# Transformer block with two half-step gated FFNs around grouped-query attention

A Trainium2 kernel in raw Bass, and a series of changes to it. Each change is traced through the code, then its result is given.

Two gated feed-forward passes, `p` 0 and 1, each loop over `STEPS` = 7 slices of 256 hidden units, with grouped-query attention between them. Most steps replace eight block products by the seven of `SEVEN`: Pool mixes weight blocks into `s1` to `s4`, and DVE mixes tokens into `t1` to `t4`. The fp32 operands of the main products are each split into a high part copied by Act and a low remainder subtracted by Pool or DVE, and PE sums three matmuls into one of eight PSUM banks. The programs of the engines are static and meet only through counting semaphores: `full` and `evac` for each bank, `ffn_hi` and `ffn_lo` counted by position in `SPLITS`, `fac_hi` and `fac_lo` by position in `SCALES`, and `d_hi_done` and `d_done` by `gate_nth`. SP loads the weights, and `wait_for_room` holds an FFN weight load until the step before has read its raw region.

## The inputs

The reference program's inputs, by name, type and shape:

~~~text
L0_attn_x: float32 [2, 512, 512]
L0_attn_Wq: float32 [4096, 512]
L0_attn_Wk: float32 [1024, 512]
L0_attn_Wv: float32 [1024, 512]
L0_attn_Wo: float32 [512, 4096]
L0_attn_q_norm_w: float32 [128]
L0_attn_k_norm_w: float32 [128]
L0_ffn_gate_w: float32 [1792, 512]
L0_ffn_gate_su: float32 [1792, 4]
L0_ffn_gate_sv: float32 [4, 512]
L0_ffn_up_w: float32 [1792, 512]
L0_ffn_up_su: float32 [1792, 4]
L0_ffn_up_sv: float32 [4, 512]
L0_ffn_down_w: float32 [512, 1792]
L0_ffn_down_su: float32 [512, 4]
L0_ffn_down_sv: float32 [4, 1792]
~~~

## The kernel

This version passes the check below. Parts that the changes do not touch are left out, as marked.

~~~python
import itertools
from collections import namedtuple
from contextlib import ExitStack
import numpy as np
import concourse.bass as bass
from concourse import mybir
F32, F32R, I32 = mybir.dt.float32, mybir.dt.float32r, mybir.dt.int32
ALU = mybir.AluOpType
ACT = mybir.ActivationFunctionType
AX = mybir.AxisListType
P = 128
BANKS = 8
B, S, DM = 2, 512, 512
KC = DM // P
TB = S // P
H, HKV, HD = 32, 8, 128
G = H // HKV
QW = G * HD
QKW = QW + HD
QKVW = QKW + HD
FI = 1792
R = 4
CH = 2
STACK = 2 * 4 * R
STEPS = FI // P // CH
KINDS = ("gu0", "gu1", "down")
NK = len(KINDS)
LN_EPS, RMS_EPS = 1e-5, 1e-6
MASKED = -1e30
NEWTONS = 3
ROOT_MAGIC = 1597463007.0
SLOPE0 = 2 ** -(2 ** -(np.log2(H) - 3))
assert abs(SLOPE0 ** G - 0.5) < 1e-12
COLS = dict(gu0=2 * DM, gu1=2 * DM, down=CH * DM)
START = dict(gu0=0, gu1=2 * DM, down=4 * DM)
FFN_W = 4 * DM + CH * DM
BLOCK = 2 * 2 * P
assert FFN_W == KC * QKVW and G * DM <= FFN_W
SEVEN = {1: ("a11", "b11", "y"), 2: ("a12", "b21", "x"), 6: ("s2", "t2", "y"), 5: ("s1", "t1", "z"),
         7: ("s3", "t3", "y"), 4: ("a22", "t4", "y"), 3: ("s4", "b22", "z")}
Y_BANKS, Z_BANKS = range(0, 2), range(2, 4)
PLAIN = (0, STEPS - 1), (0,)
A = ("a11", "a12", "a21", "a22")
MIXES = ("t1", "t2", "t3", "t4")
GATED = ((0, 0), (1, 1), (1, 0), (0, 1))
UNITS = HKV * B * TB
LEAD = 4
CHUNKS = KC + 2
AHEAD = CHUNKS - KC
Result = namedtuple("Result", "bank nth")
def build(nc, scaled, x, ffn_w, ffn_fac, ffn_fix, factor_lo, w_qkv, w_o, norm_w, out):
# ... lines 52 to 54 left out
    with ExitStack() as ctx:
        def sb(name, shape, dt=F32, stack=ctx):
            return stack.enter_context(nc.sbuf_tensor(name, [P, *shape], dt))
        def semaphore(name):
            return ctx.enter_context(nc.semaphore(name))
        full = [semaphore(f"full{i}") for i in range(BANKS)]
        evac = [semaphore(f"evac{i}") for i in range(BANKS)]
        banks = [ctx.enter_context(nc.psum_tensor(f"bank{i}", [P, 512], F32)) for i in range(BANKS)]
        x_in = [semaphore(f"x_in{t}") for t in range(B * TB)]
        fix_in, norm_in, x_out = semaphore("fix_in"), semaphore("norm_in"), semaphore("x_out")
        w_in = {k: semaphore(f"w_in_{k}") for k in (*KINDS, "qkv", "o")}
        w_out = {k: semaphore(f"w_out_{k}") for k in KINDS}
        fac_in = {k: semaphore(f"fac_in_{k}") for k in KINDS}
        fix_hi, fac_hi, ffn_hi, qkv_hi, o_hi = (semaphore(f"{n}_hi") for n in ("fix", "fac", "ffn", "qkv", "o"))
        xn_hi, d_hi_done, kT_hi_done, qT_hi_done, probT_hi_done, oT_hi_done = (
            semaphore(f"{n}_hi_done") for n in ("xn", "d", "kT", "qT", "probT", "oT"))
        rows_copied, v_hi_done, exp_done, prob_done = (semaphore(n) for n in ("rows_copied", "v_hi_done", "exp_done", "prob_done"))
        fix_lo, fac_lo, ffn_lo, qkv_lo, o_lo = (semaphore(f"{n}_lo") for n in ("fix", "fac", "ffn", "qkv", "o"))
        xn_pool_done = semaphore("xn_pool_done")
        squares_done, rows_normed, bias_done, q_scale_done, ident_done, zeroed = (
            semaphore(n) for n in ("squares_done", "rows_normed", "bias_done", "q_scale_done", "ident_done", "zeroed"))
        weights_mixed, whole_done = semaphore("weights_mixed"), semaphore("whole_done")
        mix_done, mix_hi_done, mix_lo_done, silu_done, product_done = (
            semaphore(n) for n in ("mix_done", "mix_hi_done", "mix_lo_done", "silu_done", "product_done"))
        xn_done, d_done, sums_done, root_done, ln_root_done, inverse_done, own = (
            semaphore(n) for n in ("xn_done", "d_done", "sums_done", "root_done", "ln_root_done", "inverse_done", "own"))
# ... lines 81 to 86 left out
        ROOTS = 2 * (G + 1)
# ... lines 88 to 96 left out
        LEFT, RIGHT = lo_rows[:, 0:1], lo_rows[:, 1:2]
# ... lines 98 to 143 left out
        def unit(n):
            g, bi = divmod(n, B * TB)
            return g, *divmod(bi, TB)
        def seven(p, s):
            return s not in PLAIN[p]
        def gate_nth(p, s, c, b):
            return (p * STEPS + s) * CH * B + (GATED.index((c, b)) if seven(p, s) else b * CH + c)
        SCALES = [(0, kind) for kind in KINDS] + [(1, kind) for kind in KINDS] + [(2, "gu0"), (2, "gu1")]
        for s in range(2, STEPS - 1):
            SCALES += [(s + 1, "gu0"), (s + 1, "gu1"), (s, "down")]
        SCALES.append((STEPS - 1, "down"))
        SPLITS = []
        for p in range(2):
            SPLITS += [(p, 0, block) for block in (*A, "d0", "d1")] + [(p, 1, "a11"), (p, 1, "a12")]
            for s in range(1, STEPS):
                downs = [(p, s, "d0"), (p, s, "d1")]
                if not seven(p, s):
                    SPLITS += downs
                    continue
                SPLITS += [(p, s, block) for block in ("a22", "s2", "s1", "s3", "s4")]
                after = [(p, s + 1, "a11"), (p, s + 1, "a12")] if s + 1 < STEPS else []
                SPLITS += downs + after if s == 1 else after + downs
                if after and not seven(p, s + 1):
                    SPLITS += [(p, s + 1, "a21"), (p, s + 1, "a22")]
        def split_nth(p, s, block):
            return SPLITS.index((p, s, block))
        def kind_of(block):
            return "down" if block[0] == "d" else "gu0" if block in ("a11", "a12") else "gu1"
        def place(p, block):
            raw, h, l = room[p]
            mixed, mixed_h, mixed_l, _ = more[p]
            if block[0] in "ad":
                at = ("a11", "a12", "a21", "a22", "d0", "d1").index(block)
                return tuple(t[:, at * BLOCK:(at + 1) * BLOCK] for t in (raw, h, l))
            m = int(block[1]) - 1
            if block == "s3":
                return mixed[:, m, :], *place(p, "a21")[1:]
            at = ("s1", "s2", "s4").index(block)
            return mixed[:, m, :], mixed_h[:, at, :], mixed_l[:, at, :]
        def sevens(p, s):
            return sum(seven(*at) for at in itertools.product(range(2), range(STEPS)) if at <= (p, s))
        def xn_nth(L, b, t):
            return (L * B + b) * TB + t
        XN_DVE = [(L, b, t) for L, b in ((0, 0), (0, 1), (1, 0), (1, 1), (2, 1)) for t in range(TB)]
        XN_POOL = [(2, 0, t) for t in range(TB)]
        LN_ORDER = [(0, 0, 0), (0, 1, 0), (1, 0, 0), (1, 1, 0), (2, 0, 0), (2, 1, 0)]
        MIX_ORDER = (0, 2, 1, 3)
# ... lines 191 to 197 left out
        def tensor_program():
            made, taken, rotation = [0] * BANKS, [0] * BANKS, [range(BANKS)]
            def result(*key, bank=None):
# ... lines 201 to 207 left out
                return r, banks[r.bank]
            def matmul3(bank, left, right, first, last, more=False):
                (lh, ll), (rh, rl) = left, right
                pe.matmul(bank, lh, rh, start=first, stop=False, skip_group_check=more)
                pe.matmul(bank, lh, rl, start=False, stop=False, skip_group_check=more)
                return pe.matmul(bank, ll, rh, start=False, stop=last, skip_group_check=more)
            def scale_weights(s, kind):
                pe.wait_ge(fac_lo, SCALES.index((s, kind)) + 1)
                if s == 0:
                    pe.wait_ge(fix_lo, 2 if kind == "down" else 1)
                for half in range(2):
                    r, bank = result("scale", s, kind, half)
                    if kind == "down":
                        last = pe.matmul(bank[:, :], fac_all[kind][:, half * P:(half + 1) * P], fix_all[:, DM:2 * DM],
                                         start=True, stop=True)
                    else:
                        for n in range(KC // 2):
                            k = half * (KC // 2) + n
                            last = pe.matmul(bank[:, n * 2 * P:(n + 1) * 2 * P], fix_all[:, k * P:(k + 1) * P], fac_all[kind][:, :],
                                             start=True, stop=True, skip_group_check=True)
                    last.then_inc(full[r.bank], 1)
# ... lines 229 to 238 left out
            def gate_up(p, s, c, b, halves=(0, 1)):
                _, w_h, w_l = room[p]
                pe.wait_ge(ffn_lo, split_nth(p, s, A[2 * c + 1]) + 1)
                turned = results["xn", 2 * p, b, TB - 1]
                pe.wait_ge(evac[turned.bank], turned.nth)
                for half in halves:
                    r, bank = result("gate_up", p, s, c, b, half)
                    for k in range(KC):
                        w = START[KINDS[c]] + (2 * k + half) * P
                        w = slice(w, w + P)
                        tokens = slice(b * S, (b + 1) * S)
                        last = matmul3(bank[:, :], (w_h[:, w], w_l[:, w]), (xnT_hi[:, k, tokens], xnT_lo[:, k, tokens]),
                                       k == 0, k == KC - 1)
                    last.then_inc(full[r.bank], 1)
            def down(p, s, b, blocks=range(TB)):
                _, w_h, w_l = room[p]
                _, _, d_hi, d_lo = gated[p]
                pe.wait_ge(ffn_lo, split_nth(p, s, "d1") + 1)
                pe.wait_ge(d_done, max(gate_nth(p, s, c, b) for c in range(CH)) + 1)
                for t in blocks:
                    r, bank = result("down", p, s, b, t)
                    tokens = slice(t * P, (t + 1) * P)
                    for c in range(CH):
                        w = START["down"] + c * DM
                        w = slice(w, w + DM)
                        last = matmul3(bank[:, :], (d_hi[:, c, b, tokens], d_lo[:, c, b, tokens]), (w_h[:, w], w_l[:, w]),
                                       c == 0, c == CH - 1)
                    last.then_inc(full[r.bank], 1)
            def product(p, s, m):
                block, tokens, sum_in = SEVEN[m]
                _, w_h, w_l = place(p, block)
                pe.wait_ge(ffn_lo, split_nth(p, s, block) + 1)
                if tokens in MIXES:
                    at = MIXES.index(tokens)
# ... lines 273 to 296 left out
            def ffn_second(p):
                product(p, 1, 1)
                product(p, 1, 2)
                down(p, 0, 1)
                if p == 0:
                    scale_weights(1, "down")
                product(p, 1, 5)
                product(p, 1, 6)
                product(p, 1, 7)
                if p == 0:
                    scale_weights(2, "gu0")
                product(p, 1, 4)
                if p == 0:
                    scale_weights(2, "gu1")
                product(p, 1, 3)
# ... lines 312 to 453 left out
        def scalar_program():
            def load_first():
# ... lines 456 to 458 left out
                act.dma_start(fac_raw["gu0"], ffn_fac[0, 0]).then_inc(fac_in["gu0"], 16)
            def stack_factors(s, kind):
                act.wait_ge(fac_in[kind], 16 * (s + 1))
                if s:
                    r = results["scale", s - 1, kind, 1]
                    act.wait_ge(full[r.bank], r.nth)
                act.activation(fac[kind], fac_raw[kind], ACT.Copy, scale=LEFT if kind == "down" else RIGHT).then_inc(fac_hi, 1)
            def split(p, s, *blocks):
                for block in blocks:
                    raw, h, _ = place(p, block)
                    kind = kind_of(block)
                    if block[0] == "s":
                        act.wait_ge(weights_mixed, 4 * sevens(p, s) - 4 + int(block[1]))
                    elif p == 0:
                        r = results["scale", s, kind, (0 if block in ("a11", "a21", "d0") else 1)]
                        act.wait_ge(evac[r.bank], r.nth)
                    else:
                        act.wait_ge(w_in[kind], 16 * (STEPS + s + 1))
                    r = None
                    if s == 0:
                        r = results["kv", UNITS - 1] if p else None
                    elif kind == "down" and block[0] == "d":
                        r = results["down", p, s - 1, 1, TB - 1]
                    elif seven(p, s - 1):
                        m = next(m for m, (a, _, _) in SEVEN.items() if a == ("s3" if block == "a21" else block))
                        r = results["product", p, s - 1, m, 1]
                    elif block not in ("s1", "s2", "s4"):
                        r = results["gate_up", p, s - 1, 0 if kind == "gu0" else 1, 1, 1]
                    if r:
                        act.wait_ge(full[r.bank], r.nth)
                    act.copy(h, raw).then_inc(ffn_hi, 1)
            def turn_normed(L, b, blocks=range(TB)):
                for t in blocks:
                    r = results["xn", L, b, t]
                    cols = slice(b * S + t * P, b * S + (t + 1) * P)
                    act.wait_ge(full[r.bank], r.nth)
                    turned = banks[r.bank][:, :].rearrange("p (k c) -> p k c", k=KC)
                    if b and L != 1:
                        act.copy(whole[b][:, :, t * P:(t + 1) * P], turned)
                    act.copy(xnT_hi[:, :, cols], turned).then_inc(xn_hi, 1)
            def gate_up(p, s, c, b):
                silu, d, d_hi, d_lo = gated[p]
                gate, up = (results["gate_up", p, s, c, b, half] for half in range(2))
                act.wait_ge(full[gate.bank], gate.nth)
                act.activation(silu[:, c, :], banks[gate.bank][:, :], ACT.Silu).then_inc(evac[gate.bank], 1)
                act.wait_ge(evac[up.bank], up.nth)
                act.copy(d_hi[:, c, b, :], d[:, c, :]).then_inc(d_hi_done, 1)
            def partial_sum(p, s, m, half):
                r = results["product", p, s, m, half]
                act.wait_ge(full[r.bank], r.nth)
                act.copy(more[p][3][:, (1, 6, 7).index(m), half, :], banks[r.bank][:, :]).then_inc(evac[r.bank], 1)
            def silu_of(p, s, c, b):
                silu, _, _, _ = gated[p]
                at = GATED.index((c, b))
                if (c, b) == (1, 0):
                    r = results["product", p, s, 4, 0]
                    act.wait_ge(full[r.bank], r.nth)
                    act.activation(silu[:, at % 2, :], banks[r.bank][:, :], ACT.Silu).then_inc(evac[r.bank], 1)
                else:
                    r = results["product", p, s, {0: 2, 1: 5, 3: 3}[at], 0]
                    act.wait_ge(evac[r.bank], r.nth)
                    act.activation(silu[:, at % 2, :], silu[:, at % 2, :], ACT.Silu).then_inc(silu_done, 1)
            def product_hi(p, s, c, b):
                _, d, d_hi, _ = gated[p]
                at = GATED.index((c, b))
                if (c, b) == (1, 0):
                    r = results["product", p, s, 4, 1]
                    act.wait_ge(evac[r.bank], r.nth)
                else:
                    act.wait_ge(product_done, 3 * sevens(p, s) - 2 + min(at, 2))
                act.copy(d_hi[:, c, b, :], d[:, at % 2, :]).then_inc(d_hi_done, 1)
            def mix_hi(p, *ats):
                for at in ats:
                    act.wait_ge(mix_done, p * len(MIXES) + MIX_ORDER.index(at) + 1)
                    act.copy(mixes[p][0][:, at, :, :], mixed_tokens(at)).then_inc(mix_hi_done, 1)
            def ffn_first(p):
                gate_up(p, 0, 0, 0)
                gate_up(p, 0, 1, 0)
                turn_normed(2 * p, 1)
                if p == 0:
                    for kind in KINDS:
                        stack_factors(1, kind)
                gate_up(p, 0, 0, 1)
                split(p, 1, "a11", "a12")
                gate_up(p, 0, 1, 1)
                mix_hi(p, 0, 1)
            def ffn_second(p):
                partial_sum(p, 1, 1, 0)
                partial_sum(p, 1, 1, 1)
                split(p, 1, "a22", "s2")
                silu_of(p, 1, 0, 0)
                product_hi(p, 1, 0, 0)
                split(p, 1, "s1")
                mix_hi(p, 2, 3)
                split(p, 1, "s3", "s4", "d0", "d1")
                if p == 0:
                    stack_factors(2, "gu0")
                    stack_factors(2, "gu1")
                partial_sum(p, 1, 6, 0)
                partial_sum(p, 1, 6, 1)
                partial_sum(p, 1, 7, 0)
                silu_of(p, 1, 1, 1)
                partial_sum(p, 1, 7, 1)
                silu_of(p, 1, 1, 0)
                product_hi(p, 1, 1, 1)
                split(p, 2, "a11")
                product_hi(p, 1, 1, 0)
                split(p, 2, "a12")
            def ffn_step(p, s):
                after = s + 1 < STEPS
                silu_of(p, s - 1, 0, 1)
                partial_sum(p, s, 1, 0)
                product_hi(p, s - 1, 0, 1)
                partial_sum(p, s, 1, 1)
                split(p, s, "a22", "s2", "s1", "s3", "s4")
                if p == 0:
                    stack_factors(s + 1, "gu0")
                if after:
                    split(p, s + 1, "a11")
                silu_of(p, s, 0, 0)
                if after:
                    split(p, s + 1, "a12")
                if p == 0:
                    stack_factors(s + 1, "gu1")
                partial_sum(p, s, 6, 0)
                product_hi(p, s, 0, 0)
                partial_sum(p, s, 6, 1)
                if p == 0:
                    stack_factors(s, "down")
                split(p, s, "d0", "d1")
                partial_sum(p, s, 7, 0)
                silu_of(p, s, 1, 1)
                partial_sum(p, s, 7, 1)
                silu_of(p, s, 1, 0)
                product_hi(p, s, 1, 1)
                product_hi(p, s, 1, 0)
                if after and not seven(p, s + 1):
                    split(p, s + 1, "a21", "a22")
            def ffn_last(p):
                if p == 0:
                    silu_of(p, STEPS - 2, 0, 1)
                    product_hi(p, STEPS - 2, 0, 1)
                    stack_factors(STEPS - 1, "down")
                    gate_up(p, STEPS - 1, 0, 0)
                    split(p, STEPS - 1, "d0", "d1")
                    split_qkv(0, range(KC))
                    gate_up(p, STEPS - 1, 1, 0)
                    gate_up(p, STEPS - 1, 0, 1)
                    gate_up(p, STEPS - 1, 1, 1)
                else:
                    silu_of(p, STEPS - 1, 0, 1)
                    product_hi(p, STEPS - 1, 0, 1)
# ... lines 611 to 619 left out
            def split_qkv(g, chunks):
                act.wait_ge(w_in["qkv"], 16 * (g + 1))
                for k in chunks:
                    if g * KC + k >= CHUNKS:
                        r = results["kv", (g - 1 if k >= AHEAD else g - 2) * B * TB + B * TB - 1]
                        act.wait_ge(full[r.bank], r.nth)
                    act.copy(qkv_h[(g * KC + k) % CHUNKS], qkv_raw[:, k, :]).then_inc(qkv_hi, 1)
# ... lines 627 to 731 left out
        def vector_program():
# ... lines 733 to 766 left out
            def normalize(L, b, blocks=range(TB)):
                dve.wait_ge(ln_root_done, LN_ORDER.index((L, b, blocks[0])) + 1)
                for t in blocks:
# ... lines 770 to 772 left out
                    dve.tensor_scalar(xn[:, t, :], xr[:, b * TB + t, :], mv[:, b * TB + t, 0:1], ln_root[:, t:t + 1],
                                      ALU.subtract, ALU.mult).then_inc(xn_done, 1)
            def scale_weights(s, kind):
                raw = early_room[0]
                dve.wait_ge(w_in[kind], 16 * (s + 1))
                for half in range(2):
                    r = results["scale", s, kind, half]
                    cols = slice(START[kind] + half * DM, START[kind] + (half + 1) * DM)
                    dve.wait_ge(full[r.bank], r.nth)
                    dve.tensor_tensor(raw[:, cols], banks[r.bank][:, :], raw[:, cols], ALU.mult).then_inc(evac[r.bank], 1)
            def turn_normed(L, b, blocks=range(TB)):
                for t in blocks:
                    r = results["xn", L, b, t]
                    cols = slice(b * S + t * P, b * S + (t + 1) * P)
                    dve.wait_ge(xn_hi, xn_nth(L, b, t) + 1)
                    dve.tensor_tensor(xnT_lo[:, :, cols], banks[r.bank][:, :].rearrange("p (k c) -> p k c", k=KC),
                                      xnT_hi[:, :, cols].bitcast(F32), ALU.subtract).then_inc(evac[r.bank], 1)
            def gate_up(p, s, c, b):
                silu, d, d_hi, d_lo = gated[p]
                gate, up = (results["gate_up", p, s, c, b, half] for half in range(2))
                dve.wait_ge(evac[gate.bank], gate.nth)
                dve.wait_ge(full[up.bank], up.nth)
                dve.tensor_tensor(d[:, c, :], banks[up.bank][:, :], silu[:, c, :], ALU.mult).then_inc(evac[up.bank], 1)
                dve.wait_ge(d_hi_done, gate_nth(p, s, c, b) + 1)
                dve.tensor_tensor(d_lo[:, c, b, :], d[:, c, :], d_hi[:, c, b, :].bitcast(F32), ALU.subtract).then_inc(d_done, 1)
            def down(p, s, b, blocks=range(TB)):
                for t in blocks:
                    r = results["down", p, s, b, t]
                    row = xr[:, b * TB + t, :]
                    dve.wait_ge(full[r.bank], r.nth)
                    dve.scalar_tensor_tensor(row, banks[r.bank][:, :], 0.5, row, ALU.mult, ALU.add).then_inc(evac[r.bank], 1)
                    if p == 0 and s == STEPS - 1:
                        dve.wait_ge(evac[r.bank], r.nth)
                        statistics(b * TB + t)
            def add_up(p, s, c, b, half):
                silu, d, _, _ = gated[p]
                at = GATED.index((c, b))
                m, before = {0: (2, 1), 1: (5, 7), 3: (3, 6)}[at]
                taken = results["product", p, s, before, half]
                if half == 0:
                    dve.wait_ge(d_done, (p * STEPS + s) * CH * B + at - 1)
                r = results["product", p, s, m, half]
                dve.wait_ge(evac[taken.bank], taken.nth)
                dve.wait_ge(full[r.bank], r.nth)
                dve.tensor_tensor((d if half else silu)[:, at % 2, :], banks[r.bank][:, :],
                                  more[p][3][:, (1, 6, 7).index(before), half, :], ALU.add).then_inc(evac[r.bank], 1)
            def gated_product(p, s, c, b):
                silu, d, _, _ = gated[p]
                at = GATED.index((c, b))
                if (c, b) == (1, 0):
                    dve.wait_ge(d_done, (p * STEPS + s) * CH * B + at - 1)
                    gate, up = (results["product", p, s, 4, half] for half in range(2))
                    dve.wait_ge(evac[gate.bank], gate.nth)
                    dve.wait_ge(full[up.bank], up.nth)
                    dve.tensor_tensor(d[:, at % 2, :], banks[up.bank][:, :], silu[:, at % 2, :], ALU.mult).then_inc(evac[up.bank], 1)
                else:
                    up = results["product", p, s, {0: 2, 1: 5, 3: 3}[at], 1]
                    dve.wait_ge(evac[up.bank], up.nth)
                    dve.wait_ge(silu_done, 3 * sevens(p, s) - 2 + min(at, 2))
                    dve.tensor_tensor(d[:, at % 2, :], d[:, at % 2, :], silu[:, at % 2, :], ALU.mult).then_inc(product_done, 1)
            def product_lo(p, s, c, b):
                _, d, d_hi, d_lo = gated[p]
                at = GATED.index((c, b))
                dve.wait_ge(d_hi_done, gate_nth(p, s, c, b) + 1)
                dve.tensor_tensor(d_lo[:, c, b, :], d[:, at % 2, :], d_hi[:, c, b, :].bitcast(F32), ALU.subtract).then_inc(d_done, 1)
            def added_product(p, s, c, b):
                add_up(p, s, c, b, 0)
                add_up(p, s, c, b, 1)
                gated_product(p, s, c, b)
            def mix_tokens(p, *ats):
                b11, b21, b12, b22 = (whole[b][:, k:k + 2, :] for b, k in ((0, 0), (0, 2), (1, 0), (1, 2)))
                for at in ats:
                    if at == 0:
                        dve.wait_ge(whole_done, 2 * p + 1)
                    if at == 1:
                        dve.wait_ge(mix_done, p * len(MIXES) + MIX_ORDER.index(0) + 1)
                    if at == 3:
                        dve.wait_ge(whole_done, 2 * p + 2)
                        dve.wait_ge(mix_done, p * len(MIXES) + MIX_ORDER.index(1) + 1)
                    left, right = ((b12, b11), (b22, b11), (b22, b12), (b21, b22))[at]
                    dve.tensor_tensor(mixed_tokens(at), left, right, ALU.subtract).then_inc(mix_done, 1)
            def mix_lo(p, *ats):
                for at in ats:
                    t_h, t_l = (t[:, at, :, :] for t in mixes[p])
                    dve.wait_ge(mix_hi_done, p * len(MIXES) + at + 1)
                    dve.tensor_tensor(t_l, mixed_tokens(at), t_h.bitcast(F32), ALU.subtract).then_inc(mix_lo_done, 1)
            def ffn_first(p):
                if p == 0:
                    normalize(0, 1)
                gate_up(p, 0, 0, 0)
                if p == 1:
                    normalize(2, 1)
                gate_up(p, 0, 1, 0)
                turn_normed(2 * p, 1)
                down(p, 0, 0)
                mix_tokens(p, 0, 2)
                gate_up(p, 0, 0, 1)
                if p == 0:
                    scale_weights(1, "gu0")
                mix_tokens(p, 1)
                gate_up(p, 0, 1, 1)
                if p == 0:
                    scale_weights(1, "gu1")
                mix_tokens(p, 3)
                mix_lo(p, 0, 1)
            def ffn_second(p):
                added_product(p, 1, 0, 0)
                product_lo(p, 1, 0, 0)
                down(p, 0, 1)
                mix_lo(p, 2, 3)
                if p == 0:
                    scale_weights(1, "down")
                added_product(p, 1, 1, 1)
                if p == 0:
                    scale_weights(2, "gu0")
                gated_product(p, 1, 1, 0)
                product_lo(p, 1, 1, 1)
                product_lo(p, 1, 1, 0)
                if p == 0:
                    scale_weights(2, "gu1")
            def ffn_step(p, s):
                added_product(p, s - 1, 0, 1)
                product_lo(p, s - 1, 0, 1)
                down(p, s - 1, 0)
# ... lines 897 to 946 left out
            def values_lo(n):
# ... lines 948 to 950 left out
                dve.tensor_tensor(v_l[:, b, t, :], banks[r.bank][:, HD:2 * HD], v_h[:, b, t, :].bitcast(F32),
                                  ALU.subtract).then_inc(evac[r.bank], 1)
            def sum_squares(n):
                dve.wait_ge(squares_done, n + 1)
                dve.tensor_reduce(sums[:, n % 2, :], square[:, n % 2, :, :], AX.X, ALU.add).then_inc(sums_done, 1)
            def pair_roots(n):
                dve.wait_ge(sums_done, n + 2)
# ... lines 958 to 961 left out
            def turn_rows(n):
# ... lines 963 to 965 left out
                dve.scalar_tensor_tensor(qT_l[:, :, :], banks[r.bank][:, :].rearrange("p (h q) -> p h q", h=G), q_scale[:, g:g + 1],
                                         qT_h[:, :, :].bitcast(F32), ALU.mult, ALU.subtract).then_inc(evac[r.bank], 1)
                r = results["turn_k", n]
                cols = slice(t * P, (t + 1) * P)
                dve.wait_ge(kT_hi_done, n + 1)
                dve.tensor_tensor(kT_l[:, cols], banks[r.bank][:, 0:P], kT_h[:, cols].bitcast(F32), ALU.subtract).then_inc(evac[r.bank], 1)
            def scores(n):
                g, _, i = unit(n)
                keys = (i + 1) * P
                for h in range(G):
                    r = results["scores", n, h]
                    dve.wait_ge(full[r.bank], r.nth)
                    dve.tensor_tensor_reduce(prob[:, h, 0:keys], banks[r.bank][:, 0:keys], bias[:, h, S - keys:S],
                                             -(2.0 ** -g), -MASKED, ALU.add, ALU.min, neg_top[:, h:h + 1]).then_inc(evac[r.bank], 1)
            def invert_sums(n):
                dve.wait_ge(exp_done, n + 1)
                dve.reciprocal(inverse[:, :], total[:, :]).then_inc(inverse_done, 1)
            def turn_probabilities(n):
                for j in range(unit(n)[2] + 1):
                    r = results["turn_prob", n, j]
                    dve.wait_ge(probT_hi_done, probT_nth(n, j) + 1)
                    dve.tensor_tensor(probT_l[:, j, :, :], banks[r.bank][:, :].rearrange("p (h q) -> p h q", h=G),
                                      probT_h[:, j, :, :].bitcast(F32), ALU.subtract).then_inc(evac[r.bank], 1)
            def weigh_values(n):
                r = results["values", n]
                dve.wait_ge(oT_hi_done, n + 1)
                dve.tensor_tensor(oT_l[:, :, :], banks[r.bank][:, :].rearrange("p (h q) -> p h q", h=G), oT_h[:, :, :].bitcast(F32),
                                  ALU.subtract).then_inc(evac[r.bank], 1)
            def project_out(n):
                _, b, t = unit(n)
                r = results["out", n]
                row = xr[:, b * TB + t, :]
                dve.wait_ge(full[r.bank], r.nth)
                dve.tensor_tensor(row, banks[r.bank][:, :], row, ALU.add).then_inc(evac[r.bank], 1)
            def output_statistics(n):
                _, b, t = unit(n)
# ... lines 1002 to 1062 left out
        def pool_program():
            def rest(lo, raw, hi):
                return pool.tensor_tensor(lo, raw, hi.bitcast(F32), ALU.subtract)
            def stack_factors(s, kind):
                pool.wait_ge(fac_hi, SCALES.index((s, kind)) + 1)
                rest(fac[kind], fac_raw[kind], fac[kind]).then_inc(fac_lo, 1)
            def split(p, s, *blocks):
                for block in blocks:
                    raw, h, l = place(p, block)
                    pool.wait_ge(ffn_hi, split_nth(p, s, block) + 1)
                    rest(l, raw, h).then_inc(ffn_lo, 1)
            def mix_weights(p, s):
                if p == 0:
                    r = results["scale", s, "gu1", 1]
                    pool.wait_ge(evac[r.bank], r.nth)
                else:
                    pool.wait_ge(w_in["gu0"], 16 * (STEPS + s + 1))
                    pool.wait_ge(w_in["gu1"], 16 * (STEPS + s + 1))
                    if s == 1:
                        r = results["out", UNITS - 1]
                        pool.wait_ge(full[r.bank], r.nth)
                if s > 1:
                    pool.wait_ge(ffn_lo, split_nth(p, s - 1, "s4") + 1)
                a11, a12, a21, a22, s1, s2, s3, s4 = (place(p, block)[0] for block in (*A, "s1", "s2", "s3", "s4"))
                before = 4 * sevens(p, s) - 4
                pool.tensor_tensor(s1, a21, a22, ALU.add).then_inc(weights_mixed, 1)
                pool.wait_ge(weights_mixed, before + 1)
                pool.tensor_tensor(s2, s1, a11, ALU.subtract).then_inc(weights_mixed, 1)
                pool.tensor_tensor(s3, a11, a21, ALU.subtract).then_inc(weights_mixed, 1)
                pool.wait_ge(weights_mixed, before + 2)
                pool.tensor_tensor(s4, a12, s2, ALU.subtract).then_inc(weights_mixed, 1)
            def whole_tokens(p):
                r = results["xn", 2 * p, 0, TB - 1]
                pool.wait_ge(evac[r.bank], r.nth)
                r = results["xn", 2 * p, 1, TB - 1]
                pool.wait_ge(full[r.bank], r.nth)
                for k in (0, 2):
                    pool.tensor_tensor(whole[0][:, k:k + 2, :], xnT_hi[:, k:k + 2, 0:S].bitcast(F32), xnT_lo[:, k:k + 2, 0:S].bitcast(F32),
                                       ALU.add).then_inc(whole_done, 1)
            def normalize(L, b):
                pool.wait_ge(ln_root_done, LN_ORDER.index((L, b, 0)) + 1)
                for t in range(TB):
                    r = results["xn", L - 1, 1, t]
                    pool.wait_ge(full[r.bank], r.nth)
                    pool.tensor_scalar(xn[:, t, :], xr[:, b * TB + t, :], mv[:, b * TB + t, 0:1], ln_root[:, t:t + 1],
                                       ALU.subtract, ALU.mult).then_inc(xn_pool_done, 1)
            def split_qkv(g, chunks):
                for k in chunks:
                    at = (g * KC + k) % CHUNKS
                    pool.wait_ge(qkv_hi, g * KC + k + 1)
                    rest(qkv_l[at], qkv_raw[:, k, :], qkv_h[at]).then_inc(qkv_lo, 1)
# ... lines 1114 to 1128 left out
            def slot(n):
# ... lines 1130 to 1136 left out
                elif n < UNITS - 1:
                    if n == UNITS - 3:
                        normalize(2, 0)
                    split(1, 0, *(("a11", "a12"), ("a21", "a22"), ("d0", "d1"))[n + LEAD - UNITS])
                if g < HKV - 1 and at == LEAD - 2:
                    split_qkv(g + 1, range(AHEAD))
                if g < HKV - 1 and at == LEAD - 1:
                    split_qkv(g + 1, range(AHEAD, KC))
            def ffn(p):
                if p == 0:
                    stack_factors(1, "gu0")
                whole_tokens(p)
                if p == 0:
                    stack_factors(1, "gu1")
                    stack_factors(1, "down")
                split(p, 1, "a11", "a12")
                mix_weights(p, 1)
                split(p, 1, "a22", "s2", "s1", "s3", "s4", "d0", "d1")
                if p == 0:
                    stack_factors(2, "gu0")
                    stack_factors(2, "gu1")
                split(p, 2, "a11", "a12")
                mix_weights(p, 2)
                for s in range(2, STEPS):
                    after = s + 1 < STEPS
                    if not seven(p, s):
                        continue
                    split(p, s, "a22", "s2", "s1", "s3", "s4")
                    if p == 0:
                        stack_factors(s + 1, "gu0")
                    if after:
                        split(p, s + 1, "a11", "a12")
                    if p == 0:
                        stack_factors(s + 1, "gu1")
                        stack_factors(s, "down")
                    if after and seven(p, s + 1):
                        mix_weights(p, s + 1)
                    split(p, s, "d0", "d1")
                    if after and not seven(p, s + 1):
                        split(p, s + 1, "a21", "a22")
                if p == 0:
                    stack_factors(STEPS - 1, "down")
                    split(p, STEPS - 1, "d0", "d1")
            pool.memset(fix_all[:, :].bitcast(F32), 0.0).then_inc(zeroed, 1)
            for kind in KINDS:
                pool.memset(fac_all[kind][:, :].bitcast(F32), 0.0).then_inc(zeroed, 1)
            pool.memset(ident[:, :], 0.0).then_inc(ident_done, 1)
            pool.wait_ge(ident_done, 1)
# ... lines 1185 to 1187 left out
            rest(fix[:, 0:DM], fix_raw[:, 0:DM], fix[:, 0:DM]).then_inc(fix_lo, 1)
            stack_factors(0, "gu0")
            stack_factors(0, "gu1")
            pool.wait_ge(fix_hi, 2)
            rest(fix[:, DM:2 * DM], fix_raw[:, DM:2 * DM], fix[:, DM:2 * DM]).then_inc(fix_lo, 1)
# ... lines 1193 to 1220 left out
        def sync_program():
            def load_factors(s, kind):
                if s:
                    sp.wait_ge(fac_lo, SCALES.index((s - 1, kind)) + 1)
                sp.dma_start(fac_raw[kind], ffn_fac[s, KINDS.index(kind)]).then_inc(fac_in[kind], 16)
            def wait_for_room(p, s, kind):
                if kind == "gu0" and seven(p, s - 1):
                    sp.wait_ge(weights_mixed, 4 * sevens(p, s - 1))
                else:
                    sp.wait_ge(ffn_lo, split_nth(p, s - 1, {"gu0": "a12", "gu1": "a22", "down": "d1"}[kind]) + 1)
            def load_ffn(s, kind):
                if s:
                    wait_for_room(0, s, kind)
                    sp.wait_ge(w_out[kind], 16 * s)
                cols = slice(START[kind], START[kind] + COLS[kind])
                sp.dma_start(early_room[0][:, cols], ffn_w[s, :, cols]).then_inc(w_in[kind], 16)
            def keep_scaled(s, kind):
                r = results["scale", s, kind, 1]
                sp.wait_ge(evac[r.bank], r.nth)
                cols = slice(START[kind], START[kind] + COLS[kind])
                sp.dma_start(scaled[s, :, cols], early_room[0][:, cols]).then_inc(w_out[kind], 16)
# ... lines 1242 to 1247 left out
            def load_qkv(g):
                if g:
                    sp.wait_ge(o_lo, g * G)
                else:
                    r = results["product", 0, STEPS - 2, 4, 1]
                    sp.wait_ge(full[r.bank], r.nth)
                sp.dma_start(late_room[0][:, 0:KC * QKVW], w_qkv[g]).then_inc(w_in["qkv"], 16)
            def load_o(g):
                sp.wait_ge(qkv_lo, (g + 1) * KC)
                sp.dma_start(late_room[0][:, 0:G * DM], w_o[g]).then_inc(w_in["o"], 16)
# ... lines 1258 to 1261 left out
            for kind in KINDS[1:]:
                sp.dma_start(fac_raw[kind], ffn_fac[0, KINDS.index(kind)]).then_inc(fac_in[kind], 16)
            for t in range(TB):
                sp.wait_ge(x_in[t], 16)
# ... lines 1266 to 1269 left out
            sp.dma_start(norm_ws[:, :], norm_w).then_inc(norm_in, 16)
            for kind in KINDS:
                load_factors(1, kind)
            for kind in KINDS:
                keep_scaled(0, kind)
            for kind in KINDS:
                load_ffn(1, kind)
            for s in range(1, STEPS - 1):
                if s == 1:
                    keep_scaled(1, "gu0")
                    keep_scaled(1, "gu1")
                else:
                    load_factors(s, "down")
                load_factors(s + 1, "gu0")
                load_factors(s + 1, "gu1")
                load_ffn(s + 1, "gu0")
                load_ffn(s + 1, "gu1")
                if s == 1:
                    keep_scaled(s, "down")
                    load_ffn(s + 1, "down")
                keep_scaled(s + 1, "gu0")
                keep_scaled(s + 1, "gu1")
                if s > 1:
                    keep_scaled(s, "down")
                    load_ffn(s + 1, "down")
            load_factors(STEPS - 1, "down")
            load_qkv(0)
            keep_scaled(STEPS - 1, "down")
            load_o(0)
            for g in range(HKV - 1):
                load_qkv(g + 1)
                load_o(g + 1)
            sp.wait_ge(o_lo, HKV * G)
            for kind in KINDS:
                load_scaled(0, kind)
            for s in range(1, STEPS):
                load_scaled(s, "gu0")
                load_scaled(s, "gu1")
                load_scaled(s, "down")
            for b in range(B):
# ... lines 1310 to 1319 left out
def kernel(**inputs):
# ... lines 1321 to 1334 left out
    four = lambda t: np.tile(t, (1, half // R, 1))
# ... lines 1336 to 1340 left out
    ffn_fix[:half, :DM], ffn_fix[half:, :DM] = (np.tile(a[f"ffn_{n}_sv"], (half // R, 1)) for n in ("gate", "up"))
    ffn_fix[:half, DM:] = np.tile(a["ffn_down_su"].T, (half // R, 1))
# ... lines 1343 to 1353 left out
    args = [nc.dram_tensor(name, v.shape, mybir.dt.from_np(v.dtype), kind="ExternalInput").ap() for name, v in arrays.items()]
    args.append(nc.dram_tensor("y", (B, S, DM), F32, kind="ExternalOutput").ap())
    scaled = nc.dram_tensor("scaled", (STEPS, P, FFN_W), F32, kind="Internal").ap()
# ... lines 1357 to 1359 left out
~~~

## The check

Each version is built for the chip and then run in the instruction-level simulator with its race detector on. The run must end, and the outputs must be finite and agree with the reference within bounds. A version can fail by a data race (a PSUM bank conflict among them), a semaphore race, a deadlock, NaN or inf, wrong values, a read of memory that it has not written, or a refusal by the build. The simulator fills memory that was never written with NaN and refuses most reads of bytes that still belong to an earlier tile.

## Change 1, to the kernel above

~~~diff
--- before.py
+++ after.py
@@ -1081,8 +1081,6 @@
                     if s == 1:
                         r = results["out", UNITS - 1]
                         pool.wait_ge(full[r.bank], r.nth)
-                if s > 1:
-                    pool.wait_ge(ffn_lo, split_nth(p, s - 1, "s4") + 1)
                 a11, a12, a21, a22, s1, s2, s3, s4 = (place(p, block)[0] for block in (*A, "s1", "s2", "s3", "s4"))
                 before = 4 * sevens(p, s) - 4
                 pool.tensor_tensor(s1, a21, a22, ALU.add).then_inc(weights_mixed, 1)
~~~

The change removes Pool's wait in `mix_weights`, for steps after the first mixed one, on the `ffn_lo` count of the previous step's `s4` split. Two things are to be checked: whether Pool's `rest` reads of the previous `s1` to `s4` are ordered before `mix_weights` overwrites them, and whether the remaining `ffn_hi` waits put Act's copies of those blocks before the same writes.

Pool's `rest(l, raw, h)` for `s1` reads `mixed[:, 0, :]`, and `pool.tensor_tensor(s1, a21, a22, ALU.add)` opens the next mix by writing it. The writes of `s2`, `s3` and `s4` come behind `pool.wait_ge(weights_mixed, before + 1)`, an increment queued after all four reads, so only `s1` is open. With `p == 0` the `scale` evacuation depends on a `fac_lo` increment that Pool queued behind those reads.

With `p == 1`, take step 3. The gate of a `gu1` load in `wait_for_room` names `"a22"`, and `SPLITS` runs `a22`, `s2`, `s1`. Of step 2's products, the `ffn_hi` counts of step 3's `a11` and `a12` need only 1 and 2 on Act, which use no `s` block. No wait covers the read of `s1`.

Each `rest` waits for its own `ffn_hi` count, so Act's copies are ordered. By the Trainium skill's GPSIMD page each core finishes its partitions' share before its next instruction, so a chip would keep this order; the semaphores do not show it, which is a data race.

Verdict: it fails with a data race.

Result: the version failed with a data race.

~~~text
RaceCondition: Single-core race (core 0)
WRITE(mixed1) without proper synchronization with prior op READ(mixed1) which is Pool instruction #357, but this WRITE is only synchronized with Pool instructions through #355.
Prior Instruction I-16131 :  PL TensorTensor wait:S[ffn_hi]>=77 out=[dt.float32r@mixed_l1_set:[[1536, 128], [1, 512]]] in=[dt.float32@mixed1_set:[[2048, 128], [1, 512]], dt.float32@mixed_h1_set:[[1536, 128], [1, 512]]] op=AluOpType.subtract  update:S[ffn_lo]++1
Current Instruction I-16142 :  PL TensorTensor wait:S[w_in_gu1]>=176 out=[dt.float32@mixed1_set:[[2048, 128], [1, 512]]] in=[dt.float32@raw_late_set+1024:[[3072, 128], [1, 512]], dt.float32@raw_late_set+1536:[[3072, 128], [1, 512]]] op=AluOpType.add  update:S[weights_mixed]++1
~~~

## Change 2, to the kernel above

~~~diff
--- before.py
+++ after.py
@@ -809,8 +809,6 @@
                 at = GATED.index((c, b))
                 m, before = {0: (2, 1), 1: (5, 7), 3: (3, 6)}[at]
                 taken = results["product", p, s, before, half]
-                if half == 0:
-                    dve.wait_ge(d_done, (p * STEPS + s) * CH * B + at - 1)
                 r = results["product", p, s, m, half]
                 dve.wait_ge(evac[taken.bank], taken.nth)
                 dve.wait_ge(full[r.bank], r.nth)
@@ -820,7 +818,6 @@
                 silu, d, _, _ = gated[p]
                 at = GATED.index((c, b))
                 if (c, b) == (1, 0):
-                    dve.wait_ge(d_done, (p * STEPS + s) * CH * B + at - 1)
                     gate, up = (results["product", p, s, 4, half] for half in range(2))
                     dve.wait_ge(evac[gate.bank], gate.nth)
                     dve.wait_ge(full[up.bank], up.nth)
@@ -1081,8 +1078,6 @@
                     if s == 1:
                         r = results["out", UNITS - 1]
                         pool.wait_ge(full[r.bank], r.nth)
-                if s > 1:
-                    pool.wait_ge(ffn_lo, split_nth(p, s - 1, "s4") + 1)
                 a11, a12, a21, a22, s1, s2, s3, s4 = (place(p, block)[0] for block in (*A, "s1", "s2", "s3", "s4"))
                 before = 4 * sevens(p, s) - 4
                 pool.tensor_tensor(s1, a21, a22, ALU.add).then_inc(weights_mixed, 1)
~~~

The change removes the `d_done` waits from `add_up` and `gated_product`, and Pool's wait in `mix_weights` on the previous step's `s4` split. Two things are to be checked: whether each write to `d[:, at % 2, :]` follows the completed `product_lo` and `product_hi` reads of that slot, and whether `mix_weights` overwrites `s1` to `s4` only after the previous step's Act and Pool reads of them.

The pairs `(1, 1)` and `(0, 1)` stand at 1 and 3 in `GATED`, so both use `d[:, 1, :]`. In pass 0 DVE's `ffn_second` ends with `gated_product(p, 1, 1, 0)`, `product_lo(p, 1, 1, 1)`, `product_lo(p, 1, 1, 0)` and a `scale_weights`. Then `ffn_step` opens with `added_product(p, s - 1, 0, 1)`, whose `add_up` with `half` 1 rewrites slot 1.

The read in `product_lo` for `(1, 1)` raises `d_done` to 6. PE's `ffn_second` waits on `d_done` in `down(p, 0, 1)`, but for 4, which is too low. The nearest chain is `product_lo` for `(1, 0)`: its `d_hi_done` count comes from Act after the `evac` of `gated_product` on `(1, 0)`, one DVE instruction ahead of that read. Act's own copy is covered by `d_hi_done` 6, but the DVE read is not ordered before the write.

In `mix_weights` the `ffn_hi` waits cover Act's copies. In pass 1 at step 3, a `gu1` load gated on `a22` leaves Pool's later read of `s1` uncovered, a second fault. Pass 0 comes first, so `d` races first.

Verdict: it fails with a data race.

Result: the version failed with a data race.

~~~text
RaceCondition: Single-core race (core 0)
WRITE(d0) without proper synchronization with prior op READ(d0) which is DVE instruction #101, but this WRITE is only synchronized with DVE instructions through #100.
Prior Instruction I-11908 : DVE TensorTensor wait:S[d_hi_done]>=6 out=[dt.float32r@d_lo0_set+1536:[[2048, 128], [1, 512]]] in=[dt.float32@d0_set+512:[[1024, 128], [1, 512]], dt.float32@d_hi0_set+1536:[[2048, 128], [1, 512]]] op=AluOpType.subtract  update:S[d_done]++1
Current Instruction I-11921 : DVE TensorTensor wait:S[full3]>=6 out=[dt.float32@d0_set+512:[[1024, 128], [1, 512]]] in=[dt.float32@bank3_set:[[512, 128], [1, 512]], dt.float32@part0_set+1536:[[3072, 128], [1, 512]]] op=AluOpType.add  update:S[evac3]++1
~~~

## Change 3, to the kernel above

This one passes the check and is taken as given; a later change starts from it.

~~~diff
--- before.py
+++ after.py
@@ -1071,7 +1071,7 @@
                     raw, h, l = place(p, block)
                     pool.wait_ge(ffn_hi, split_nth(p, s, block) + 1)
                     rest(l, raw, h).then_inc(ffn_lo, 1)
-            def mix_weights(p, s):
+            def mix_weights(p, s, first=True, second=True):
                 if p == 0:
                     r = results["scale", s, "gu1", 1]
                     pool.wait_ge(evac[r.bank], r.nth)
@@ -1085,12 +1085,14 @@
                     pool.wait_ge(ffn_lo, split_nth(p, s - 1, "s4") + 1)
                 a11, a12, a21, a22, s1, s2, s3, s4 = (place(p, block)[0] for block in (*A, "s1", "s2", "s3", "s4"))
                 before = 4 * sevens(p, s) - 4
-                pool.tensor_tensor(s1, a21, a22, ALU.add).then_inc(weights_mixed, 1)
-                pool.wait_ge(weights_mixed, before + 1)
-                pool.tensor_tensor(s2, s1, a11, ALU.subtract).then_inc(weights_mixed, 1)
-                pool.tensor_tensor(s3, a11, a21, ALU.subtract).then_inc(weights_mixed, 1)
-                pool.wait_ge(weights_mixed, before + 2)
-                pool.tensor_tensor(s4, a12, s2, ALU.subtract).then_inc(weights_mixed, 1)
+                if first:
+                    pool.tensor_tensor(s1, a21, a22, ALU.add).then_inc(weights_mixed, 1)
+                    pool.wait_ge(weights_mixed, before + 1)
+                    pool.tensor_tensor(s2, s1, a11, ALU.subtract).then_inc(weights_mixed, 1)
+                if second:
+                    pool.tensor_tensor(s3, a11, a21, ALU.subtract).then_inc(weights_mixed, 1)
+                    pool.wait_ge(weights_mixed, before + 2)
+                    pool.tensor_tensor(s4, a12, s2, ALU.subtract).then_inc(weights_mixed, 1)
             def whole_tokens(p):
                 r = results["xn", 2 * p, 0, TB - 1]
                 pool.wait_ge(evac[r.bank], r.nth)
~~~

## Change 4, on top of change 3

~~~diff
--- before.py
+++ after.py
@@ -160,7 +160,7 @@
                 if not seven(p, s):
                     SPLITS += downs
                     continue
-                SPLITS += [(p, s, block) for block in ("a22", "s2", "s1", "s3", "s4")]
+                SPLITS += [(p, s, block) for block in (("s1", "s2", "s3", "a22", "s4") if s == 1 else ("a22", "s2", "s1", "s3", "s4"))]
                 after = [(p, s + 1, "a11"), (p, s + 1, "a12")] if s + 1 < STEPS else []
                 SPLITS += downs + after if s == 1 else after + downs
                 if after and not seven(p, s + 1):
@@ -539,9 +539,15 @@
                     for kind in KINDS:
                         stack_factors(1, kind)
                 gate_up(p, 0, 0, 1)
+                mix_hi(p, 0, 1)
                 split(p, 1, "a11", "a12")
+                mix_hi(p, 2, 3)
                 gate_up(p, 0, 1, 1)
-                mix_hi(p, 0, 1)
+            def stack_ahead(s):
+                if seven(0, s):
+                    stack_factors(s + 1, "gu0")
+                    stack_factors(s + 1, "gu1")
+                stack_factors(s, "down")
             def ffn_second(p):
                 partial_sum(p, 1, 1, 0)
                 partial_sum(p, 1, 1, 1)
@@ -592,13 +598,14 @@
                 silu_of(p, s, 1, 0)
                 product_hi(p, s, 1, 1)
                 product_hi(p, s, 1, 0)
+                if p == 0:
+                    stack_ahead(s + 1)
                 if after and not seven(p, s + 1):
                     split(p, s + 1, "a21", "a22")
             def ffn_last(p):
                 if p == 0:
                     silu_of(p, STEPS - 2, 0, 1)
                     product_hi(p, STEPS - 2, 0, 1)
-                    stack_factors(STEPS - 1, "down")
                     gate_up(p, STEPS - 1, 0, 0)
                     split(p, STEPS - 1, "d0", "d1")
                     split_qkv(0, range(KC))
@@ -865,23 +872,24 @@
                 gate_up(p, 0, 1, 0)
                 turn_normed(2 * p, 1)
                 down(p, 0, 0)
-                mix_tokens(p, 0, 2)
+                mix_tokens(p, 0, 2, 1, 3)
                 gate_up(p, 0, 0, 1)
                 if p == 0:
                     scale_weights(1, "gu0")
-                mix_tokens(p, 1)
+                mix_lo(p, 0, 1)
                 gate_up(p, 0, 1, 1)
                 if p == 0:
                     scale_weights(1, "gu1")
-                mix_tokens(p, 3)
-                mix_lo(p, 0, 1)
             def ffn_second(p):
-                added_product(p, 1, 0, 0)
+                add_up(p, 1, 0, 0, 0)
+                add_up(p, 1, 0, 0, 1)
+                mix_lo(p, 2)
+                down(p, 0, 1)
+                gated_product(p, 1, 0, 0)
                 product_lo(p, 1, 0, 0)
-                down(p, 0, 1)
-                mix_lo(p, 2, 3)
                 if p == 0:
                     scale_weights(1, "down")
+                mix_lo(p, 3)
                 added_product(p, 1, 1, 1)
                 if p == 0:
                     scale_weights(2, "gu0")
@@ -1144,33 +1152,39 @@
                     split_qkv(g + 1, range(AHEAD))
                 if g < HKV - 1 and at == LEAD - 1:
                     split_qkv(g + 1, range(AHEAD, KC))
+            def stack_ahead(s):
+                if seven(0, s):
+                    stack_factors(s + 1, "gu0")
+                    stack_factors(s + 1, "gu1")
+                stack_factors(s, "down")
             def ffn(p):
                 if p == 0:
-                    stack_factors(1, "gu0")
+                    for kind in KINDS:
+                        stack_factors(1, kind)
+                else:
+                    mix_weights(p, 1)
                 whole_tokens(p)
-                if p == 0:
-                    stack_factors(1, "gu1")
-                    stack_factors(1, "down")
                 split(p, 1, "a11", "a12")
-                mix_weights(p, 1)
-                split(p, 1, "a22", "s2", "s1", "s3", "s4", "d0", "d1")
+                if p == 0:
+                    mix_weights(p, 1, second=False)
+                split(p, 1, "s1", "s2")
+                if p == 0:
+                    mix_weights(p, 1, first=False)
+                split(p, 1, "s3", "a22", "s4", "d0", "d1")
                 if p == 0:
                     stack_factors(2, "gu0")
                     stack_factors(2, "gu1")
                 split(p, 2, "a11", "a12")
+                if p == 0:
+                    stack_ahead(2)
                 mix_weights(p, 2)
                 for s in range(2, STEPS):
                     after = s + 1 < STEPS
                     if not seven(p, s):
                         continue
                     split(p, s, "a22", "s2", "s1", "s3", "s4")
-                    if p == 0:
-                        stack_factors(s + 1, "gu0")
                     if after:
                         split(p, s + 1, "a11", "a12")
-                    if p == 0:
-                        stack_factors(s + 1, "gu1")
-                        stack_factors(s, "down")
                     if after and seven(p, s + 1):
                         mix_weights(p, s + 1)
                     split(p, s, "d0", "d1")
@@ -1280,21 +1294,22 @@
                 if s == 1:
                     keep_scaled(1, "gu0")
                     keep_scaled(1, "gu1")
-                else:
-                    load_factors(s, "down")
-                load_factors(s + 1, "gu0")
-                load_factors(s + 1, "gu1")
+                    load_factors(2, "gu0")
+                    load_factors(2, "gu1")
                 load_ffn(s + 1, "gu0")
                 load_ffn(s + 1, "gu1")
                 if s == 1:
                     keep_scaled(s, "down")
                     load_ffn(s + 1, "down")
+                if seven(0, s + 1):
+                    load_factors(s + 2, "gu0")
+                    load_factors(s + 2, "gu1")
+                load_factors(s + 1, "down")
                 keep_scaled(s + 1, "gu0")
                 keep_scaled(s + 1, "gu1")
                 if s > 1:
                     keep_scaled(s, "down")
                     load_ffn(s + 1, "down")
-            load_factors(STEPS - 1, "down")
             load_qkv(0)
             keep_scaled(STEPS - 1, "down")
             load_o(0)
~~~

The change reorders step 1's splits and mixes, moves token mixing earlier, moves factor loading ahead, and moves factor stacking ahead through `stack_ahead`. Two things are to be checked: whether Act and Pool each call `stack_factors` exactly once per `SCALES` entry in that order, and whether Act's `ffn_second` copies step 1's blocks in the order of `SPLITS`, so that each `ffn_hi` count denotes the block Pool reads.

`SCALES` holds 21 entries, three of them for step 0. For the other 18, Pool's `ffn` calls `stack_factors` three times for step 1, twice for step 2, three times in `stack_ahead(2)`, and once for `(STEPS - 1, "down")`: nine calls. Act calls it for `(4, "gu0")` twice, through `stack_ahead(s + 1)` at step 2 and directly at step 3. Neither follows `SCALES`. The missing entries start at `(4, "gu0")`, though, and step 1 of pass 0 runs earlier.

There `SPLITS` now has eight entries up to `(0, 1, "a12")`, then `s1` at index 8, `s2` at 9, `s3` at 10, `a22` at 11. Act's `ffn_second` still runs `split(p, 1, "a22", "s2")` and only later `split(p, 1, "s1")`. Act's ninth `ffn_hi` increment is therefore `a22`, the tenth `s2`, the eleventh `s1`.

Pool's `split(p, 1, "s1", "s2")` waits for `split_nth` + 1 = 9. The copy of `a22` releases it, and `rest` reads `mixed_h[:, 0, :]`, which Act fills two `ffn_hi` increments later. This is the first mixed step of pass 0, so Pool reads memory never written.

Verdict: it reads memory that it has not written, or goes out of bounds.

Result: the version read memory that it had not written, or went out of bounds.

~~~text
RuntimeError: Attempt to read data for sbuf tensor mixed_h0 (id: 42) accessed memory that's uninitialized
~~~

## Change 5, to the kernel above

This one passes the check and is taken as given; later changes start from it.

~~~diff
--- before.py
+++ after.py
@@ -820,7 +820,6 @@
                 silu, d, _, _ = gated[p]
                 at = GATED.index((c, b))
                 if (c, b) == (1, 0):
-                    dve.wait_ge(d_done, (p * STEPS + s) * CH * B + at - 1)
                     gate, up = (results["product", p, s, 4, half] for half in range(2))
                     dve.wait_ge(evac[gate.bank], gate.nth)
                     dve.wait_ge(full[up.bank], up.nth)
~~~

## Change 6, on top of change 5

~~~diff
--- before.py
+++ after.py
@@ -809,8 +809,6 @@
                 at = GATED.index((c, b))
                 m, before = {0: (2, 1), 1: (5, 7), 3: (3, 6)}[at]
                 taken = results["product", p, s, before, half]
-                if half == 0:
-                    dve.wait_ge(d_done, (p * STEPS + s) * CH * B + at - 1)
                 r = results["product", p, s, m, half]
                 dve.wait_ge(evac[taken.bank], taken.nth)
                 dve.wait_ge(full[r.bank], r.nth)
@@ -820,6 +818,7 @@
                 silu, d, _, _ = gated[p]
                 at = GATED.index((c, b))
                 if (c, b) == (1, 0):
+                    dve.wait_ge(d_done, (p * STEPS + s) * CH * B + at - 1)
                     gate, up = (results["product", p, s, 4, half] for half in range(2))
                     dve.wait_ge(evac[gate.bank], gate.nth)
                     dve.wait_ge(full[up.bank], up.nth)
~~~

The change removes the `d_done` wait from `add_up` and puts the `(1, 0)` wait back into `gated_product`. Two things are to be checked: whether `add_up` with `half` 1 writes `d[:, at % 2, :]` only after the earlier `product_lo` and `product_hi` reads of that slot, and whether `add_up` with `half` 0 writes `silu[:, at % 2, :]` only after the earlier product has read it.

For step 1 of pass 0, `d_done` reaches 4 from step 0, 5 from `product_lo` on `(0, 0)`, and 6 from `product_lo` on `(1, 1)`, which reads `d[:, 1, :]`. The next writer of slot 1 is `add_up` on `(0, 1)` with `half` 1, reached by `added_product(p, s - 1, 0, 1)` in `ffn_step`. Its waits are an `evac` count from Act's `partial_sum` and a `full` count from PE.

The restored wait asks for 4 + 2 - 1 = 5, and it stands in `gated_product(p, 1, 1, 0)`, issued before `product_lo(p, 1, 1, 1)`. The later `product_lo` on `(1, 0)` waits for `d_hi_done` 7, which Act gives after that same `gated_product`. Act's read of slot 1 is covered by `d_hi_done` 6. None of the write's waits leads back to DVE's own read or to an instruction queued behind it, so the write races.

With `half` 0, `silu[:, 1, :]` was last read by `gated_product` on `(1, 1)`. It raises `product_done`, `product_hi` waits for that, and `product_lo` waits for `d_hi_done` 6. The `silu` write is ordered; the `d` write is not.

Verdict: it fails with a data race.

Result: the version failed with a data race.

~~~text
RaceCondition: Single-core race (core 0)
WRITE(d0) without proper synchronization with prior op READ(d0) which is DVE instruction #101, but this WRITE is only synchronized with DVE instructions through #100.
Prior Instruction I-11909 : DVE TensorTensor wait:S[d_hi_done]>=6 out=[dt.float32r@d_lo0_set+1536:[[2048, 128], [1, 512]]] in=[dt.float32@d0_set+512:[[1024, 128], [1, 512]], dt.float32@d_hi0_set+1536:[[2048, 128], [1, 512]]] op=AluOpType.subtract  update:S[d_done]++1
Current Instruction I-11922 : DVE TensorTensor wait:S[full3]>=6 out=[dt.float32@d0_set+512:[[1024, 128], [1, 512]]] in=[dt.float32@bank3_set:[[512, 128], [1, 512]], dt.float32@part0_set+1536:[[3072, 128], [1, 512]]] op=AluOpType.add  update:S[evac3]++1
~~~
